# A change to a kernel

A Trainium2 kernel in raw Bass. Each change is traced through the code before it is run; then its result is given, and at the end why.

## The inputs

From the reference program:

~~~python
kernel_name = 'mk_vit_tower_cls_d4_tok_img768_r4_af86bf'
~~~

The reference program's inputs, by name, type and shape:

~~~text
x: float32 [64, 64, 64, 3]
cls_tok: float32 [1, 1, 192]
L0_tok_W: float32 [768, 192]
L0_tok_b: float32 [192]
L0_tok_pos_emb: float32 [16, 192]
L0_attn_qkv_w: float32 [576, 192]
L0_attn_qkv_b: float32 [576]
L0_attn_proj_w: float32 [192, 192]
L0_attn_proj_b: float32 [192]
L0_attn_q_norm_w: float32 [16]
L0_attn_k_norm_w: float32 [16]
L0_ffn_norm1_w: float32 [192]
L0_ffn_w_qkv: float32 [192, 1152]
L0_ffn_w_out: float32 [768, 192]
L0_ffn_norm2_w: float32 [192]
L0_ffn_w_router: float32 [192, 16]
L0_ffn_w_gate_up: float32 [16, 192, 768]
L0_ffn_w_down: float32 [16, 384, 192]
L1_attn_A_real: float32 [192, 64]
L1_attn_A_imag: float32 [192, 64]
L1_attn_B_mat: float32 [192, 64]
L1_attn_C_mat: float32 [192, 64]
L1_attn_log_delta: float32 [192]
L1_ffn_w1: float32 [768, 192]
L1_ffn_b1: float32 [768]
L1_ffn_alpha_w1: float32 [768]
L1_ffn_alpha_a1: float32 [192]
L1_ffn_w2: float32 [192, 768]
L1_ffn_b2: float32 [192]
L1_ffn_alpha_w2: float32 [192]
L1_ffn_alpha_a2: float32 [768]
L2_attn_qkv_w: float32 [576, 192]
L2_attn_qkv_b: float32 [576]
L2_attn_qkv_B: float32 [576, 192]
L2_attn_proj_w: float32 [192, 192]
L2_attn_proj_b: float32 [192]
L2_attn_proj_B: float32 [192, 192]
L2_ffn_moe0_W1: float32 [192, 768]
L2_ffn_moe0_b1: float32 [768]
L2_ffn_moe0_W2: float32 [768, 192]
L2_ffn_moe0_b2: float32 [192]
L2_ffn_A1_W: float32 [5, 192, 768]
L2_ffn_A1_b: float32 [5, 768]
L2_ffn_A2_W: float32 [5, 768, 192]
L2_ffn_A2_b: float32 [5, 192]
L2_ffn_G_W: float32 [6, 192, 2]
L2_ffn_mids: int32 [64]
L3_attn_sp_w: float32 [16, 192]
L3_attn_sp_b: float32 [16]
L3_attn_in_w: float32 [576, 192]
L3_attn_in_b: float32 [576]
L3_attn_out_w: float32 [192, 192]
L3_attn_out_b: float32 [192]
L3_attn_qw: float32 []
L3_ffn_Wg: float32 [192, 4]
L3_ffn_bg: float32 [4]
L3_ffn_W1: float32 [4, 192, 768]
L3_ffn_b1: float32 [4, 768]
L3_ffn_W2: float32 [4, 768, 192]
L3_ffn_b2: float32 [4, 192]
~~~

## The kernel

This version passes the check below. Parts that the changes do not touch are left out, as marked.

~~~python
from contextlib import ExitStack
import numpy as np
import concourse.bass as bass
from concourse import mybir
from concourse.alu_op_type import AluOpType as ALU
F32 = mybir.dt.float32
BF16 = mybir.dt.bfloat16
I32 = mybir.dt.int32
U32 = mybir.dt.uint32
ACT = mybir.ActivationFunctionType
AX_X = mybir.AxisListType.X
B = 64
NP = 16
N = NP + 1
T = B * N
D = 192
HD = 96
HN = 12
HW = 16
HH = HN // 2
NC = 4
IC = B // NC
CW = IC * N
GI = 8
GPC = IC // GI
NG = B // GI
GW = GI * N
SLOT = 32
# ... lines 29 to 46 left out
class Env:
# ... lines 48 to 59 left out
    def idle_products(self, n, bank, width=512):
        for _ in range(n):
            self.nc.tensor.matmul(self.ps[bank][:, 0:width], self.ident, self.con[:, 0:width], start=True, stop=True)
# ... lines 63 to 75 left out
def cols(env, name):
    a, n = COLS[name]
    return env.vec[:, a:a + n]
def chunk(ap3, c):
    return ap3[:, :, c * CW:(c + 1) * CW]
class Norm:
    def __init__(self, env, name, x, done, counts, var_banks=(1,) * NC, left=0):
        self.env, self.x, self.done, self.counts, self.var_banks = env, x, done, counts, list(var_banks)
# ... lines 84 to 92 left out
    def mean(self, pe, c):
# ... lines 94 to 101 left out
        nc, env = self.env.nc, self.env
# ... lines 103 to 105 left out
    def centre(self, dve, c):
        nc, env = self.env.nc, self.env
        dve.wait_ge(self.mean_ready, c + 1)
        nc.vector.tensor_tensor(chunk(self.x, c), chunk(env.h, c), env.ps[self.mean_bank][0:HD, None, 0:CW].broadcast_to([HD, 2, CW]),
                                ALU.subtract).then_inc(self.centred, 1)
    def square(self, act, c):
        nc, env = self.env.nc, self.env
        act.wait_ge(self.centred, c + 1)
        if c >= 2:
            act.wait_ge(self.var_ready, c - 1)
        nc.scalar.activation(env.sq[:, c % 2], chunk(self.x, c), ACT.Square).then_inc(self.squared, 1)
    def var(self, pe, c):
        nc, env = self.env.nc, self.env
# ... lines 119 to 126 left out
    def rstd(self, act, c):
        nc, env = self.env.nc, self.env
        act.wait_ge(self.var_ready, c + 1)
        if c >= 2:
            act.wait_ge(self.ready, c - 1)
        nc.scalar.activation(env.rs[:, c % 2], env.ps[self.var_banks[c]][0:HD, 0:CW], ACT.Ln, bias=env.ln_eps[0:HD, :]).then_inc(self.log_var, 1)
        act.wait_ge(self.log_var, c + 1)
        nc.scalar.activation(env.rs[:, c % 2], env.rs[:, c % 2], ACT.Exp, scale=-0.5).then_inc(self.rstd_ready, 1)
    def scale(self, dve, c):
        nc, env = self.env.nc, self.env
        dve.wait_ge(self.rstd_ready, c + 1)
        nc.vector.tensor_tensor(chunk(self.x, c), chunk(self.x, c), env.rs[:, c % 2, None, :].broadcast_to([HD, 2, CW]),
                                ALU.mult).then_inc(self.ready, 1)
# ... lines 140 to 146 left out
class Weights:
    def __init__(self, env, region, name, dram):
        self.env, self.region, self.name, self.dram = env, region, name, dram
        self.allocate()
    def sb(self, n, shape, dt=F32):
        return self.region.enter_context(self.env.nc.sbuf_tensor(f"{self.name}_{n}", shape, dt))
# ... lines 153 to 245 left out
class Response:
    def __init__(self, env, region, dram):
        nc = env.nc
        def sb(n, shape):
            return region.enter_context(nc.sbuf_tensor("response_" + n, shape, F32))
        self.env, self.prm_dram, self.steps = env, dram["prm"], 0
# ... lines 252 to 357 left out
    def sum_up(self, dve):
        dve.wait_ge(self.ready, 1)
        self.env.nc.vector.reduce_sum(self.env.taps[:], self.y[:], AX_X)
def stage_tokens(env, patches, w, pos, response, ahead=()):
    nc = env.nc
    with ExitStack() as ctx:
# ... lines 364 to 371 left out
        ln = Norm(env, "tok_ln", env.x, placed, [2 * (c + 1) for c in range(NC)], var_banks=(1, 2, 3, 1), left=1)
# ... lines 373 to 418 left out
        def _(dve):
# ... lines 420 to 425 left out
            for c in range(NC):
                for m in range(2):
                    dve.wait_ge(embedded, 2 * c + m + 1)
                    src = env.ps[2 * c + m][0:HD, 0:IC * NP].rearrange("p (i n) -> p i n", n=NP)
# ... lines 430 to 452 left out
def stage_narrow_attention(env, name, weights, rms=False, quantum=False, response=None, ahead=(), before=None, left=0, first_rms=None, router=None):
    nc = env.nc
    x, ps = env.x, env.ps
    HP = HN + 1 if quantum else HN
    with ExitStack() as ctx:
# ... lines 458 to 470 left out
        pt = sb("pt", [N * HH, 2, 4, 128])
# ... lines 472 to 474 left out
        ct = sb("ct", [128, 2, 2, D])
# ... lines 476 to 478 left out
        xt_ready, xt_taken = sem("xt_ready"), sem("xt_taken")
        qk_evicted, k_spread = sem("qk_evicted"), [sem("k0_spread"), sem("k1_spread")]
        vt_zero, v_padded, v_taken, v_written, v_in = sem("vt_zero"), sem("v_padded"), sem("v_taken"), sem("v_written"), [sem("v0_in"), sem("v1_in")]
        qk_ready = qk_evicted
        if rms:
            rsq = sb("rsq", [HD, 2, CW])
            rrs = sb("rrs", [HD, 2, CW])
            head_sq, head_ms, head_log, head_rstd, head_scaled = (
                sem(n) for n in ("head_squared", "head_ms", "head_log", "head_rstd", "head_scaled"))
            qk_ready = head_scaled
        if quantum:
# ... lines 490 to 496 left out
            gated_b = sb("gated_b", [HD, 2, 2])
            gated_mask = sb("gated_mask", [128, 4])
            tiny = sb("tiny", [128, 2])
            (s_proj, s_taken, s_squared, s_norm, s_factor, s_scaled, ov_squared, fid_ready, spread, qt_ready, qt_moved, gate_step) = (
                sem(n) for n in (
                    "s_proj", "s_taken", "s_squared", "s_norm", "s_factor", "s_scaled", "overlap_squared", "fidelity_ready",
# ... lines 503 to 508 stand in the diff
        ln = Norm(env, name + "_ln", x, added, [2 * (c + 1) for c in range(NC)], var_banks=(0,) * NC, left=left)
        L = NC - 1
        if first_rms is not None:
            first_rms.bank, first_rms.ready_src = ps[3], ln.ready
        carried = range(before.kept, NC) if before is not None else ()
# ... lines 514 to 516 left out
        NT = 4
        @block.sync
        def _(sp):
            def write_values(c):
                rows = v_rows[c, 0:2 * CW].rearrange("(a t) d -> t a d", a=2)
                for u in range(2):
                    sp.wait_ge(v_taken, 2 * c + 1)
                    sp.dma_start(rows[128 * u:128 * (u + 1)], vtok[:, c % 2, u * D:(u + 1) * D].rearrange("p (a d) -> p a d", a=2)).then_inc(v_written, 16)
                for a in range(2):
                    sp.wait_ge(v_taken, 2 * c + 2)
                    sp.dma_start(rows[256:CW, a], vtok[SLOT * (a + 1) - (CW - 256):SLOT * (a + 1), c % 2, 2 * D:2 * D + HD]).then_inc(v_written, 16)
            def read_values(c):
# ... lines 529 to 531 left out
                else:
                    sp.wait_ge(ctx_ready, GPC * (c - 1))
                for h in range(HH):
                    sp.dma_start(vt_rows[h::HH, c % 2, :, h * HW:(h + 1) * HW],
                                 bass.AP(v_rows.tensor, c * (2 * CW + 1) * HD + h * HW, [[HD, N + 1], [N * HD, 2 * IC], [1, HW]])).then_inc(v_in[c % 2], 16)
# ... lines 537 to 548 left out
        def _(pe):
# ... lines 550 to 558 left out
            def project_k(c):
                for m in range(2):
# ... lines 561 to 568 stand in the diff
                if c in carried:
                    pe.wait_ge(before.ready, c + 1)
# ... lines 571 to 579 stand in the diff
                        nc.tensor.matmul(v_bank[:, u * D:(u + 1) * D], tokens, wqkv[:, a, 2 * D:3 * D], start=a == 0, stop=a == 1)
                for a in range(2):
                    tokens = chunk(x, c)[:, a, CW - SLOT:CW]
                    for m in range(2):
                        last = nc.tensor.matmul(v_bank[SLOT * m:SLOT * (m + 1), 2 * D:2 * D + HD], tokens,
                                                wqkv[:, a, 2 * D + m * HD:2 * D + (m + 1) * HD], start=a == 0, stop=a == 1)
                last.then_inc(v_proj, 1)
            def states():
                for m in range(2):
                    for a in range(2):
                        for c in range(NC):
                            last = nc.tensor.matmul(ps[4 + m][SLOT * c:SLOT * (c + 1), 0:CW], wsp[:, a, m * SLOT:(m + 1) * SLOT],
                                                    chunk(x, c)[:, a], start=a == 0, stop=a == 1)
                    last.then_inc(s_proj, 1)
            def state_norms():
                pe.wait_ge(s_taken, 2)
                pe.wait_ge(s_squared, 1)
# ... lines 597 to 609 stand in the diff
                for a in range(2):
                    pe.wait_ge(k_spread[a], c + 1)
                if g >= 2:
                    pe.wait_ge(shifted, g - 1)
# ... lines 614 to 616 left out
                for i in range(GI):
                    i16 = (g % GPC) * GI + i
                    for a in range(2):
                        o = (i // 4) * HN * N + a * HH * N
                        last = nc.tensor.matmul(bank[SLOT * (i % 4):SLOT * (i % 4 + 1), o:o + HH * N],
# ... lines 622 to 628 stand in the diff
                    o = 2 * HN * N + (i // 4) * 2 * N
                    last = nc.tensor.matmul(bank[SLOT * (i % 4):SLOT * (i % 4 + 1), o:o + 2 * N],
                                            st[SLOT * c:SLOT * (c + 1), 0, i16 * N:i16 * N + SLOT], st[SLOT * c:SLOT * (c + 1), :, i16 * N:(i16 + 1) * N],
                                            start=True, stop=True)
                last.then_inc(scored, 1)
# ... lines 634 to 640 stand in the diff
                        last = nc.tensor.transpose(ps[6][0:4 * N, (2 * f + a) * HD:(2 * f + a + 1) * HD],
                                                   x[:, a, o:o + 4 * N], env.ident[0:HD, 0:HD])
# ... lines 643 to 656 stand in the diff
                c = g // GPC
# ... lines 658 to 671 stand in the diff
            def turn_fidelities(c):
                pe.wait_ge(spread, 2 * GPC * (c + 1))
                if c:
                    pe.wait_ge(ln.log_var, c)
                for g in range(GPC):
                    for f in range(2):
                        o = (2 * g + f) * 128
                        last = nc.tensor.transpose(ps[0][0:4 * N, o:o + QR],
                                                   px[0:QR, g, f].rearrange("p i k -> p (i k)"), env.ident[0:QR, 0:QR])
# ... lines 681 to 694 stand in the diff
                pe.wait_ge(ctx_evicted, 2 * GPC * (c + 1))
                for m in range(2):
# ... lines 697 to 705 left out
                    if quantum:
                        pe.wait_ge(qt_moved, c + 1)
                        pe.wait_ge(xt_taken, GPC * (c + 1))
                    for f in range(2 * GPC if quantum else 0):
                        last = nc.tensor.matmul(to[0:HD, f * 4 * N:(f + 1) * 4 * N], xt[:, f // 2, f % 2, m],
                                                qt[:, f // 2, f % 2].rearrange("p (i n) -> p i n", n=SLOT)[:, :, 0:N],
                                                start=False, stop=f == 2 * GPC - 1)
                    last.then_inc(o_proj, 1)
# ... lines 714 to 792 stand in the diff
                if router is None:
                    env.idle_products(1, 2)
                else:
                    pe.wait_ge(router.small_in, 48)
                    pe.wait_ge(ln.ready, L)
# ... lines 798 to 804 left out
        def _(act):
            pre = name
            def take(c, t):
# ... lines 808 to 810 left out
                if c >= 2:
                    if is_k:
                        act.wait_ge(k_spread[m], c - 1)
                    else:
                        act.wait_ge(scored, GPC * (c - 1))
                dst = (k if is_k else q)[:, c % 2, m, 0:CW]
                bias = cols(env, pre + ("_kb" if is_k else "_qb"))[0:HD, m:m + 1]
                nc.scalar.activation(dst, ps[2 + m][0:HD, 0:CW], ACT.Identity, bias=bias).then_inc(qk_evicted, 1)
                if rms:
                    act.wait_ge(qk_evicted, n + 1)
                    if n >= 2:
                        act.wait_ge(head_ms, n - 1)
                    nc.scalar.activation(rsq[:, n % 2], dst, ACT.Square).then_inc(head_sq, 1)
            def take_states():
                for m in range(2):
                    act.wait_ge(s_proj, m + 1)
                    nc.scalar.activation(st[:, m, 0:CW], ps[4 + m][:, 0:CW], ACT.Identity,
                                         bias=cols(env, name + ("_spb", "_spbx")[m])).then_inc(s_taken, 1)
                act.wait_ge(s_taken, 1)
                nc.scalar.activation(ssq[:], st[:, 0, 0:CW], ACT.Square).then_inc(s_squared, 1)
            def take_norms(n):
# ... lines 832 to 838 left out
            def square_overlaps(g):
# ... lines 840 to 842 left out
                nc.scalar.activation(osq[:, g % 2].rearrange("p f e k -> p (f e k)"), ps[4 + g % 2][:, 2 * HN * N:2 * HN * N + 4 * N],
                                     ACT.Square, scale=HW ** 0.25).then_inc(ov_squared, 1)
            def head_rms(t):
# ... lines 846 to 852 stand in the diff
                act.wait_ge(v_proj, c + 1)
                if c >= 2:
                    act.wait_ge(v_written, 64 * (c - 1))
                nc.scalar.activation(vtok[:, c % 2, 0:2 * D], v_bank[:, 0:2 * D], ACT.Copy).then_inc(v_taken, 1)
                nc.scalar.activation(vtok[0:64, c % 2, 2 * D:2 * D + HD], v_bank[0:64, 2 * D:2 * D + HD], ACT.Copy).then_inc(v_taken, 1)
            def take_inputs(g):
                act.wait_ge(xt_ready, g + 1)
                if g >= 2:
                    act.wait_ge(o_proj, 2 * (g // GPC))
                nc.scalar.activation(xt[:, g % 2].rearrange("p f a d -> p (f a d)"), ps[6][0:4 * N, 0:4 * HD],
                                     ACT.Copy).then_inc(xt_taken, 1)
            def exponent(g):
                act.wait_ge(shifted, g + 1)
                nc.scalar.activation(p[:, g % 2], p[:, g % 2], ACT.Exp, scale=HW ** -0.5).then_inc(expd, 1)
            def take_weights(g):
# ... lines 868 to 874 stand in the diff
                    act.wait_ge(o_proj, 2 * c)
                nc.scalar.activation(qt[:, :, :, 0:QR], ps[0][0:4 * N, :].rearrange("p (g f q) -> p g f q", g=GPC, f=2)[:, :, :, 0:QR],
                                     ACT.Copy).then_inc(qt_moved, 1)
            def take_context(g):
                c = g // GPC
                act.wait_ge(ct_turned, g + 1)
                if c >= 2:
                    act.wait_ge(o_proj, 2 * (c - 1))
# ... lines 883 to 889 stand in the diff
            if quantum:
                act.wait_ge(gate_in, 16)
                nc.scalar.activation(gate[:, 0:1], gate[:, 0:1], ACT.Exp, scale=-1.0).then_inc(gate_step, 1)
# ... lines 893 to 977 stand in the diff
        @block.gpsimd
# ... lines 979 to 989 left out
        def _(dve):
            V = nc.vector
            def head_scale(c, t):
                n, m = NT * c + t, t % 2
                dst = (k if t < 2 else q)[:, c % 2, m, 0:CW]
                dve.wait_ge(head_rstd, n + 1)
                wcol = cols(env, name + ("_kn" if t < 2 else "_qn"))[0:HD, 0:1]
                V.scalar_tensor_tensor(dst, dst, wcol, rrs[:, n % 2], ALU.mult, ALU.mult).then_inc(head_scaled, 1)
            def spread_keys(c, a):
                dve.wait_ge(qk_ready, NT * c + a + 1)
                if c >= 2:
                    dve.wait_ge(scored, GPC * (c - 1))
                V.tensor_tensor(kx[:, c % 2, a].rearrange("p i (k h) -> p i k h", h=HH),
                                k[:, c % 2, a].rearrange("p (i k) -> p i k", k=N)[:, :, :, None].broadcast_to([HD, IC, N, HH]),
                                env.head_mask[:, None, None, :].broadcast_to([HD, IC, N, HH]), ALU.mult).then_inc(k_spread[a], 1)
            def add(c):
                for m in range(2):
                    dve.wait_ge(o_proj, 2 * c + m + 1)
                    hc = chunk(env.h, c)[:, m]
                    V.scalar_tensor_tensor(hc, ps[1 - m][0:HD, 0:CW], ob[:, m:m + 1], hc,
                                           ALU.add, ALU.add).then_inc(added, 1)
            def shift(g):
# ... lines 1012 to 1028 left out
                V.tensor_tensor(pg, ps[4 + g % 2][:, 0:PC].rearrange("p (j k h) -> p j k h", j=4, h=HH),
                                mx[:, g % 2, 0:4 * HH].rearrange("p (j h) -> p j h", h=HH)[:, :, None, :].broadcast_to([128, 4, N, HH]),
                                ALU.subtract).then_inc(shifted, 1)
            def total(g):
                dve.wait_ge(expd, g + 1)
                V.reduce_sum(sm[:, g % 2, 0:4 * HH].rearrange("p (j h) -> p j h", h=HH),
                             p[:, g % 2, 0:PC].rearrange("p (j k h) -> p j h k", j=4, h=HH), AX_X).then_inc(summed, 1)
                if quantum:
                    V.reduce_sum(sm[:, g % 2, 4 * HH:], p[:, g % 2, PC:].rearrange("p (f k) -> p f k", k=N), AX_X).then_inc(summed, 1)
# ... lines 1038 to 1040 left out
                if quantum:
                    if g >= 2:
                        dve.wait_ge(qt_ready, g // GPC)
                    for f in range(2):
                        V.scalar_tensor_tensor(px[:, g % 2, f], p[:, g % 2, None, PC + f * N:PC + (f + 1) * N].broadcast_to([128, 4, N]),
                                               sm[:, g % 2, 4 * HH + f:4 * HH + f + 1], gated_mask[:, :, None].broadcast_to([128, 4, N]),
                                               ALU.mult, ALU.mult).then_inc(spread, 1)
            def scale_context(g):
                dve.wait_ge(ctx_ready, g + 1)
# ... lines 1050 to 1056 stand in the diff
                dve.wait_ge(s_factor, 4)
                V.tensor_tensor(st[:, 0, 0:CW], st[:, 0, 0:CW], srs[:], ALU.mult).then_inc(s_scaled, 1)
                dve.wait_ge(s_taken, 2)
                V.scalar_tensor_tensor(st[:, 1, 0:CW], st[:, 1, 0:CW], env.conj[:, 0:1], srs[:], ALU.mult, ALU.mult)\
                    .then_inc(s_scaled, 1)
            if quantum:
# ... lines 1063 to 1068 left out
                V.tensor_scalar(gate[:, 1:2], gate[:, 0:1], -1.0, 1.0, ALU.mult, ALU.add).then_inc(gate_step, 1)
                dve.wait_ge(gate_step, 4)
# ... lines 1071 to 1125 stand in the diff
                ln.scale(dve, L)
        return ln
class Rms:
    def __init__(self, env, name, src, dst, w, bank, ready_src=None, per_chunk=1, early=False):
        self.bank = env.ps[bank]
        new_sem = env.handed_sem if early else env.sem
        self.env, self.src, self.dst, self.w, self.ready_src, self.per_chunk = env, src, dst, w, ready_src, per_chunk
# ... lines 1133 to 1137 left out
    def square(self, act, c):
        nc, env = self.env.nc, self.env
        if self.ready_src is not None:
            act.wait_ge(self.ready_src, self.per_chunk * (c + 1))
        if c >= 2:
            act.wait_ge(self.mean_ready, c - 1)
        nc.scalar.activation(self.sq[:, c % 2], chunk(self.src, c), ACT.Square).then_inc(self.squared, 1)
    def mean(self, pe, c):
        nc, env = self.env.nc, self.env
# ... lines 1147 to 1152 left out
    def factor(self, act, c):
        nc, env = self.env.nc, self.env
# ... lines 1155 to 1160 left out
    def scale(self, dve, c):
        nc = self.env.nc
        dve.wait_ge(self.factor_ready, c + 1)
        for a in range(2):
            nc.vector.scalar_tensor_tensor(chunk(self.dst, c)[:, a], chunk(self.src, c)[:, a], self.w[0:HD, a:a + 1],
                                           self.rs[:, c % 2], ALU.mult, ALU.mult).then_inc(self.ready, 1)
def stage_wide_attention(env, name, weights, n1, before, router, ahead=()):
    nc = env.nc
    x, x2, ps = env.x, env.x2, env.ps
    JQ = QH // 2
    R = JQ * N
    KC = KVH * N
    KS = KVH * SLOT
    TQK = JQ + KVH
    NT = TQK + 2
    RB = 4
    with ExitStack() as ctx:
# ... lines 1178 to 1192 left out
        pt = sb("pt", [KS, 2, 2, GI, R])
# ... lines 1194 to 1196 left out
        L = NC - 1
        n1.bank, n1.ready_src = ps[0], before.ready
        before.mean_bank = before.var_banks[L] = 1
# ... lines 1200 to 1203 left out
        scored, masked, maxed, shifted, expd, summed, inverted, normed = (
# ... lines 1205 to 1217 left out
        def _(pe):
# ... lines 1219 to 1237 left out
            def scores(g):
# ... lines 1239 to 1261 left out
            def weigh(g, u):
# ... lines 1263 to 1278 left out
            def project_out(c, parts):
# ... lines 1280 to 1337 left out
        def _(act):
            def take(c, t):
# ... lines 1340 to 1353 left out
            def take_values(g):
                n = fill_of(g, 0)
                act.wait_ge(filled, n + 1)
                if g >= 2:
                    act.wait_ge(filled, fill_of(g - 2, 6) + 1)
                nc.scalar.activation(vt[:, g % 2].rearrange("p i d -> p (i d)"), ps[6 + n % 2][0:KS, 0:GI * WD], ACT.Copy).then_inc(moved, 1)
            def exponent(g):
                act.wait_ge(shifted, g + 1)
                nc.scalar.activation(s[:], s[:], ACT.Exp, scale=WD ** -0.5).then_inc(expd, 1)
# ... lines 1363 to 1435 left out
        def _(dve):
# ... lines 1437 to 1456 left out
            def shift(g):
# ... lines 1458 to 1519 left out
def stage_routed_ffn(env, name, router, experts, src, E, K, TL, norm_out, load_experts=False, out=None):
    nc = env.nc
    ps = env.ps
# ... lines 1523 to 1532 left out
    with ExitStack() as ctx:
# ... lines 1534 to 1541 left out
        before = sb("before", [RT, NR + 1, E])
# ... lines 1543 to 1556 left out
        if top2:
# ... lines 1558 to 1562 left out
            spare = xtok[:, 1].rearrange("p t d -> p (t d)")
# ... lines 1564 to 1585 left out
        ln = Norm(env, name + "_ln", env.x, added, [-(-(c + 1) * CW // RT) for c in range(NC)], var_banks=(1, 6, 7, 1), left=2 if norm_out else 0)
# ... lines 1587 to 1988 left out
            def add(t):
                dve.wait_ge(out_turned, t + 1)
                hc = env.h[:, :, t * RT:t * RT + rows(t)]
                V.tensor_tensor(hc, hc, ps[2 + t % 4][0:HD, 0:2 * RT].rearrange("p (a r) -> p a r", a=2)[:, :, 0:rows(t)], ALU.add)\
                    .then_inc(added, 1)
# ... lines 1994 to 2013 left out
def stage_convolution(env, name, quant, before, ahead=()):
    nc = env.nc
    x, ps = env.x, env.ps
# ... lines 2017 to 2020 left out
    with ExitStack() as ctx:
# ... lines 2022 to 2034 left out
        ln = Norm(env, name + "_ln", x, final, [2 * (c + 1) for c in range(NC)], var_banks=(1, 4, 5, 6))
# ... lines 2036 to 2043 left out
        def _(pe):
# ... lines 2045 to 2055 left out
            def turn_weights(n):
# ... lines 2057 to 2096 left out
        def _(act):
# ... lines 2098 to 2100 left out
            def take_weights(n):
                which, a, f0, count = turns[n]
                act.wait_ge(quant_step, n + 1)
                if which == 0:
                    nc.scalar.activation(q1[:, a, f0 * 128:(f0 + count) * 128], ps[2 + n % 2][0:HD, 0:count * 128], ACT.Copy).then_inc(turned, 1)
                else:
                    nc.scalar.activation(q2[:, f0:f0 + count].rearrange("p f d -> p (f d)"), ps[2 + n % 2][:, 0:count * D], ACT.Copy).then_inc(turned, 1)
# ... lines 2108 to 2149 left out
            def add(c):
                dve.wait_ge(conv_ready, c + 1)
                hc = chunk(env.h, c)[:, 0]
                V.tensor_tensor(hc, hc, ps[4 + c][0:HD, 0:CW], ALU.add).then_inc(final, 1)
                hl = env.h4[:, 1, c * IC:(c + 1) * IC, J1:]
                V.tensor_tensor(hl, hl, ps[4 + c][0:HD, CW:CW + LATE].rearrange("p (b n) -> p b n", b=IC), ALU.add).then_inc(final, 1)
# ... lines 2156 to 2205 left out
    x, ps = env.x, env.ps
# ... lines 2207 to 2221 left out
        ln = Norm(env, name + "_ln", x, added, [2 * (c + 1) for c in range(NC)], var_banks=(3, 6, 7, 3), left=1)
# ... lines 2223 to 2319 left out
            def add(c):
                dve.wait_ge(biased, 2 * (c + 1))
                for m in range(2):
                    dve.wait_ge(down_ready, 2 * c + m + 1)
                    hm = chunk(env.h, c)[:, m]
                    V.scalar_tensor_tensor(hm, ps[4 + m][0:HD, 0:CW], s2[:, m:m + 1], hm, ALU.mult, ALU.add).then_inc(added, 1)
# ... lines 2326 to 2344 left out
def stage_class_ffn(env, name, weights, before, ahead=()):
    nc = env.nc
    x, ps = env.x, env.ps
# ... lines 2348 to 2353 left out
    XW = NCLS * B
    with ExitStack() as ctx:
# ... lines 2356 to 2371 left out
        ln = Norm(env, name + "_ln", x, pair_added, [4] * NC, var_banks=(1, 4, 5, 6))
        L = NC - 1
        before.var_banks[L] = 1
# ... lines 2375 to 2455 left out
        def _(act):
# ... lines 2457 to 2469 left out
            for e, (member, pos) in enumerate(ups):
                w = B * len(range(NCLS)[pos])
                for f in range(NF):
                    act.wait_ge(up_ready, n + 1)
                    nc.scalar.activation(hx[:, member, f, pos], ps[2 + n % 2][:, 0:w].rearrange("p (n b) -> p n b", b=B), ACT.Gelu,
                                         bias=cols(env, f"{name}_eb1{e}")[:, f:f + 1]).then_inc(gelu_ready, 1)
# ... lines 2476 to 2548 left out
    head_mean = np.zeros((128, HD), np.float32)
    head_mean[:HD] = (f[:, None] // HW == f[None] // HW) / HW
    ident = np.eye(128, dtype=np.float32)
# ... lines 2552 to 2581 left out
        env = Env(nc, ctx)
        env.h = env.sb("h", [HD, 2, T])
        env.h4 = env.h[:, :, :].rearrange("p a (b n) -> p a b n", n=N)
        env.x = env.sb("x", [HD, 2, T])
        env.x2 = env.sb("x2", [HD, 2, T])
        env.taps = env.sb("taps", [HD, 2, N])
        env.sq = env.sb("ln_sq", [HD, 2, 2, CW])
        env.rs = env.sb("ln_rs", [HD, 2, CW])
        env.ln_eps = env.sb("ln_eps", [128, 1])
        env.rms_eps = env.sb("rms_eps", [128, 1])
        env.vec = env.sb("vec", [128, d["vec"].shape[1]])
        env.vec_dram = d["vec"]
        env.vec_in = env.keep_sem("vec_in")
        env.con = env.sb("con", [128, con_n])
        env.con_dram = d["con"]
        env.con_in = env.keep_sem("con_in")
# ... lines 2598 to 2600 left out
        env.mean_w, env.head_mask, env.head_mean, env.ident = con("mean_w", HD), con("head_mask", HD), con("head_mean", HD), con("ident", 128)
        env.ones, env.image_mask, env.conj = con("ones", 128), con("image_mask", 128), con("conj", 128)
        env.slot_sum = con("slot_sum", 128)
        env.earlier, env.valid, env.tile_no = con("earlier", 128), con("valid", 128), con("tile_no", 128)
        env.row_no, env.slot_no, env.expert_no = con("row_no", 128), con("slot_no", 128), con("expert_no", 128)
        env.lane_no = con("lane_no", 128)
        env.same_tile, env.same_expert = con("same_tile", 128), con("same_expert", 128)
        env.x_rows = {"moe": nc.dram_tensor("moe_x_rows", (1 + T, D), F32).ap(),
                      "f3": nc.dram_tensor("f3_x_rows", (1 + T, 2 * D), F32).ap()}
        env.y_rows = nc.dram_tensor("y_rows", (MOE_TILES * 128 + 2 * T, D), F32).ap()
        env.row_zero = env.keep_sem("row_zero")
        env.cos, env.sin, env.causal = con("cos", 128), con("sin", 128), con("causal", QH // 2 * N)
        env.psall = ctx.enter_context(nc.psum_tensor("banks", [128, 8, 512], F32))
        env.ps = [env.psall[:, i, :] for i in range(8)]
# ... lines 2615 to 2677 left out
    for n, src in (("aa1", "alpha_a1"), ("aa2", "alpha_a2")):
# ... lines 2679 to 2691 left out
    more = [("s1_ld", halves(g["L1_attn_log_delta"])), ("f1_b1", tiles(g["L1_ffn_b1"])), ("f1_aw1", tiles(g["L1_ffn_alpha_w1"])),
            ("f1_b2", halves(g["L1_ffn_b2"])), ("f1_aw2", halves(g["L1_ffn_alpha_w2"])),
            ("f2_pb1", tiles(g["L2_ffn_moe0_b1"])), ("f2_pb2", halves(g["L2_ffn_moe0_b2"])),
            ("a3_spb", slots(g["L3_attn_sp_b"])), ("a3_spbx", slots(g["L3_attn_sp_b"][swap]))]
    for e in range(5):
        more += [(f"f2_eb1{e}", tiles(g["L2_ffn_A1_b"][e])), (f"f2_eb2{e}", halves(g["L2_ffn_A2_b"][e]))]
    for n, bias, out in (("a2", g["L2_attn_qkv_b"], g["L2_attn_proj_b"]), ("a3", g["L3_attn_in_b"], g["L3_attn_out_b"])):
# ... lines 2699 to 2724 left out
~~~

## The check

Each version is built for the chip and then run in the instruction-level simulator with its race detector on. The run must end, and the outputs must be finite and agree with the reference within bounds. A version can fail by a data race, a semaphore race, a deadlock, NaN or inf, wrong values, a read of memory that it has not written, or a refusal by the build. The simulator fills memory that was never written with NaN and refuses most reads of bytes that still belong to an earlier tile.

## Change 1, to the kernel above

~~~diff
--- before.py
+++ after.py
@@ -503,6 +503,13 @@
                     "q_spread", "qt_ready", "qt_moved", "gate_step"))
         scored = sem("scored")
         v_bank = ps[6]
+        G = GPC * NC
+        turn_bank = [ps[7]] * (G - 1) + [ps[4]]
+        ctx_bank = [ps[1]] * (G - 1) + [ps[2]]
+        ctx_turn_bank = [ps[7]] * (G - 1) + [ps[5]]
+        spare = 3 if quantum else 6
+        def head_bank(t):
+            return ps[6] if t >= 4 else ps[0] if t % 2 else ps[7]
         maxed, shifted, expd, summed, inverted = (sem(n) for n in ("maxed", "shifted", "expd", "summed", "inverted"))
         pt_ready, pt_evicted, ctx_ready, ct_scaled, ct_turned, ctx_evicted, added = (
             sem(n) for n in ("pt_ready", "pt_evicted", "ctx_ready", "ct_scaled", "ct_turned", "ctx_evicted", "added"))
@@ -561,8 +568,8 @@
                     if c >= 1:
                         pe.wait_ge(qk_evicted, NT * (c - 1) + 2 + m + 1)
                     project(c, 1, k_proj, m)
-            def project_q(c):
-                for m in range(2):
+            def project_q(c, halves=(0, 1)):
+                for m in halves:
                     pe.wait_ge(qk_evicted, NT * c + m + 1)
                     project(c, 0, q_proj, m)
             def values(c):
@@ -571,9 +578,9 @@
                 if c >= 1:
                     pe.wait_ge(v_taken, 2 * c)
                 if c >= 2 and quantum:
-                    pe.wait_ge(xt_taken, 2 * (c - 2) + 1)
+                    pe.wait_ge(xt_taken, 2 * (c - 1))
                 elif c >= 2 and rms:
-                    pe.wait_ge(head_log, NT * (c - 1) + 2)
+                    pe.wait_ge(head_log, NT * c)
                 for u in range(2):
                     for a in range(2):
                         tokens = chunk(x, c)[:, a, 128 * u:128 * (u + 1)]
@@ -597,13 +604,13 @@
                 nc.tensor.matmul(ps[5][:, 0:CW], env.slot_sum, ssq[:], start=True, stop=True).then_inc(s_norm, 1)
             def head_mean_square(t):
                 pe.wait_ge(head_sq, t + 1)
-                if t == 0:
-                    pe.wait_ge(v_taken, 4)
-                elif t % NT == 2 and NT < t < NT * (NC - 1):
-                    pe.wait_ge(v_taken, 2 * (t // NT + 2))
-                if t > 0:
+                if t >= NT and t % NT == 0:
+                    pe.wait_ge(v_taken, 2 * min(t // NT + 1, NC))
+                if t >= NT:
                     pe.wait_ge(head_log, t)
-                nc.tensor.matmul(ps[6][0:HD, 0:CW], env.head_mean, rsq[:, t % 2], start=True, stop=True).then_inc(head_ms, 1)
+                elif t >= 2:
+                    pe.wait_ge(head_log, t - 1)
+                nc.tensor.matmul(head_bank(t)[0:HD, 0:CW], env.head_mean, rsq[:, t % 2], start=True, stop=True).then_inc(head_ms, 1)
             def scores(g):
                 c = g // GPC
                 pe.wait_ge(qk_ready, NT * c + NT)
@@ -622,7 +629,7 @@
                                                 q[:, c % 2, a, i16 * N:i16 * N + SLOT], kx[:, c % 2, a, i16, :],
                                                 start=True, stop=True)
                 if quantum and g == 0:
-                    env.idle_products(2, 7)
+                    env.idle_products(1, 7)
                     pe.wait_ge(s_scaled, 2)
                 for i in range(GI if quantum else 0):
                     i16 = (g % GPC) * GI + i
@@ -634,7 +641,8 @@
             def turn_inputs(g):
                 if g >= 1:
                     pe.wait_ge(xt_taken, g)
-                pe.wait_ge(v_taken, 2 * min(g // 2 + 2 + g % 2, NC))
+                if g % 2 == 0:
+                    pe.wait_ge(v_taken, 2 * min(g // 2 + 2, NC))
                 for f in range(2):
                     for a in range(2):
                         o = (g * GI + 4 * f) * N
@@ -643,14 +651,16 @@
                 last.then_inc(xt_ready, 1)
             def turn_weights(g):
                 pe.wait_ge(expd, g + 1)
-                if g % 2:
+                if g == G - 1:
+                    pe.wait_ge(shifted, g)
+                elif g % 2:
                     pe.wait_ge(pt_evicted, g)
                 elif g:
                     pe.wait_ge(ctx_evicted, 2 * g)
                 for f in range(2):
                     for a in range(2):
                         j = 2 * f + a
-                        last = nc.tensor.transpose(ps[7][0:HH * N, j * 128:(j + 1) * 128],
+                        last = nc.tensor.transpose(turn_bank[g][0:HH * N, j * 128:(j + 1) * 128],
                                                    p[:, g % 2, j * HH * N:(j + 1) * HH * N], env.ident)
                 last.then_inc(pt_ready, 1)
             def weigh(g):
@@ -658,14 +668,16 @@
                 pe.wait_ge(pt_evicted, g + 1)
                 if g % GPC == 0:
                     pe.wait_ge(v_in[c % 2], 16 * HH * (c // 2 + 1))
-                if g >= 1:
+                if g == G - 1:
+                    pe.wait_ge(qk_evicted, NT * NC)
+                elif g >= 1:
                     pe.wait_ge(ct_scaled, g)
                 if g >= 1 and g % GPC == 0:
                     pe.wait_ge(added, 2 * (g // GPC - 1) + 1)
                 for i in range(GI):
                     for a in range(2):
                         o = (i // 4) * D + a * HD
-                        last = nc.tensor.matmul(ps[1][SLOT * (i % 4):SLOT * (i % 4 + 1), o:o + HD],
+                        last = nc.tensor.matmul(ctx_bank[g][SLOT * (i % 4):SLOT * (i % 4 + 1), o:o + HD],
                                                 pt[:, g % 2, 2 * (i // 4) + a, SLOT * (i % 4):SLOT * (i % 4 + 1)],
                                                 vt[:, c % 2, a, (g % GPC) * GI + i, :], start=True, stop=True)
                 last.then_inc(ctx_ready, 1)
@@ -681,14 +693,16 @@
                 last.then_inc(qt_ready, 1)
             def turn_context(g):
                 pe.wait_ge(ct_scaled, g + 1)
-                if g % GPC == 0:
-                    pe.wait_ge(pt_evicted, g + 2)
+                if g == G - 1:
+                    pe.wait_ge(shifted, G)
+                elif g % GPC == 0:
+                    pe.wait_ge(pt_evicted, g + (1 if g == G - GPC else 2))
                 else:
                     pe.wait_ge(ctx_evicted, 2 * g)
                 for f in range(2):
                     for a in range(2):
                         j = 2 * a + f
-                        last = nc.tensor.transpose(ps[7][0:HD, j * 128:(j + 1) * 128], ct[:, g % 2, f, a * HD:(a + 1) * HD], env.ident)
+                        last = nc.tensor.transpose(ctx_turn_bank[g][0:HD, j * 128:(j + 1) * 128], ct[:, g % 2, f, a * HD:(a + 1) * HD], env.ident)
                 last.then_inc(ct_turned, 1)
             def project_out(c):
                 pe.wait_ge(wo_in, 32 if quantum else 16)
@@ -714,79 +728,98 @@
             pe.wait_ge(w_in, 16)
             if quantum:
                 pe.wait_ge(wo_in, 32)
+            if quantum:
+                states()
             values(0)
             if quantum:
-                states()
+                state_norms()
             project_k(0)
-            values(1)
-            for c in carried:
-                before.mean(pe, c)
-            if quantum:
-                env.idle_products(1, 7)
-                state_norms()
-            project_q(0)
-            for c in carried:
-                before.var(pe, c)
+            project_q(0, (0,))
             if rms:
                 head_mean_square(0)
+            project_q(0, (1,))
+            if rms:
                 head_mean_square(1)
+            values(1)
             if rms:
                 head_mean_square(2)
+                env.idle_products(1, 4)
                 head_mean_square(3)
-            env.idle_products(5 if rms else 2 if before is None else 1, 7)
+                env.idle_products(2, 4)
+                for c in carried:
+                    before.mean(pe, c)
             scores(0)
-            if rms:
-                env.idle_products(1, 7)
+            if not rms:
+                for c in carried:
+                    before.mean(pe, c)
             scores(1)
-            for c in range(NC):
-                more = c + 1 < NC
-                if more:
-                    project_k(c + 1)
-                elif first_rms is not None:
-                    first_rms.mean(pe, 0)
-                else:
-                    env.idle_products(2, 2)
+            for c in range(NC - 1):
+                project_k(c + 1)
+                if c == 0:
+                    for b in carried:
+                        before.var(pe, b)
                 if quantum:
                     turn_inputs(2 * c)
                 turn_weights(2 * c)
-                if rms and more:
+                if rms:
                     head_mean_square(NT * (c + 1))
-                if more:
-                    project_q(c + 1)
-                elif first_rms is not None:
-                    first_rms.mean(pe, 1)
-                else:
-                    env.idle_products(2, 2)
+                project_q(c + 1)
                 weigh(2 * c)
-                if rms and more:
+                if rms:
                     head_mean_square(NT * (c + 1) + 1)
                 turn_weights(2 * c + 1)
                 if c >= 1:
                     ln.mean(pe, c - 1)
-                if c + 2 < NC:
+                else:
+                    env.idle_products(1, 0, 256)
+                if rms:
+                    head_mean_square(NT * (c + 1) + 2)
+                elif quantum:
+                    turn_inputs(2 * c + 1)
+                elif c + 2 < NC:
                     values(c + 2)
-                elif not more:
-                    env.idle_products(1, 2)
-                if rms and more:
-                    head_mean_square(NT * (c + 1) + 2)
-                if quantum:
-                    turn_inputs(2 * c + 1)
+                else:
+                    pe.wait_ge(v_taken, 2 * NC)
+                    env.idle_products(2, 6)
                 turn_context(2 * c)
                 weigh(2 * c + 1)
-                if rms and more:
+                if rms:
                     head_mean_square(NT * (c + 1) + 3)
+                if rms or quantum:
+                    if c + 2 < NC:
+                        values(c + 2)
+                    elif first_rms is not None:
+                        first_rms.mean(pe, 0)
+                        env.idle_products(1, 2)
+                    else:
+                        pe.wait_ge(qk_evicted, NT * NC)
+                        env.idle_products(2, spare)
                 if c >= 1:
                     ln.var(pe, c - 1)
-                if more:
-                    scores(2 * c + 2)
+                scores(2 * c + 2)
                 turn_context(2 * c + 1)
                 if quantum:
                     turn_fidelities(c)
-                if more:
-                    scores(2 * c + 3)
-                else:
-                    env.idle_products(2, 2)
+                scores(2 * c + 3)
                 project_out(c)
+            if quantum:
+                turn_inputs(2 * L)
+            turn_weights(2 * L)
+            turn_weights(2 * L + 1)
+            ln.mean(pe, L - 1)
+            weigh(2 * L)
+            if quantum:
+                turn_inputs(2 * L + 1)
+            weigh(2 * L + 1)
+            if first_rms is not None:
+                first_rms.mean(pe, 1)
+            ln.var(pe, L - 1)
+            turn_context(2 * L)
+            turn_context(2 * L + 1)
+            if quantum:
+                turn_fidelities(L)
+            env.idle_products(1, spare)
+            project_out(L)
             if not left:
                 env.idle_products(1, 2)
                 ln.mean(pe, L)
@@ -846,7 +879,7 @@
                 act.wait_ge(head_ms, t + 1)
                 if t >= 2:
                     act.wait_ge(head_scaled, t - 1)
-                nc.scalar.activation(rrs[:, t % 2], ps[6][0:HD, 0:CW], ACT.Ln, bias=env.rms_eps[0:HD, :]).then_inc(head_log, 1)
+                nc.scalar.activation(rrs[:, t % 2], head_bank(t)[0:HD, 0:CW], ACT.Ln, bias=env.rms_eps[0:HD, :]).then_inc(head_log, 1)
                 act.wait_ge(head_log, t + 1)
                 nc.scalar.activation(rrs[:, t % 2], rrs[:, t % 2], ACT.Exp, scale=-0.5).then_inc(head_rstd, 1)
             def take_values(c):
@@ -868,7 +901,7 @@
                 act.wait_ge(pt_ready, g + 1)
                 if g >= 2:
                     act.wait_ge(ctx_ready, g - 1)
-                nc.scalar.activation(pt[:, g % 2].rearrange("p a b -> p (a b)"), ps[7][0:HH * N, 0:512], ACT.Copy).then_inc(pt_evicted, 1)
+                nc.scalar.activation(pt[:, g % 2].rearrange("p a b -> p (a b)"), turn_bank[g][0:HH * N, 0:512], ACT.Copy).then_inc(pt_evicted, 1)
             def take_fidelities(c):
                 act.wait_ge(qt_ready, c + 1)
                 if c >= 1:
@@ -883,7 +916,7 @@
                 for a in range(2):
                     o = (g % GPC) * GW
                     bias, scale = (gated_b[:, 0, a:a + 1], gate[0:HD, 1:2]) if quantum else (cols(env, pre + "_vb")[0:HD, a:a + 1], 1.0)
-                    src = ps[7][0:HD, 256 * a:256 * (a + 1)].rearrange("p (i s) -> p i s", s=SLOT)[:, :, 0:N]
+                    src = ctx_turn_bank[g][0:HD, 256 * a:256 * (a + 1)].rearrange("p (i s) -> p i s", s=SLOT)[:, :, 0:N]
                     nc.scalar.activation(cx[:, c % 2, a, o:o + GW].rearrange("p (i n) -> p i n", n=N), src, ACT.Identity,
                                          bias=bias, scale=scale).then_inc(ctx_evicted, 1)
             act.preload_act_table_set("natural_log_exp_and_others")
@@ -893,85 +926,97 @@
             act.wait_ge(pad_zero, 3 if quantum else 1)
             if quantum:
                 act.wait_ge(gate_step, 5)
+            if quantum:
+                take_states()
             take_values(0)
             if quantum:
-                take_states()
-            for t in range(2):
-                take(0, t)
-                if t == 0:
-                    take_values(1)
-                if quantum:
-                    take_norms(t)
+                take_norms(0)
+            take(0, 0)
+            if quantum:
+                take_norms(1)
+            take(0, 1)
+            if quantum:
+                take_norms(2)
             if rms:
-                before.square(act, L)
-                take(0, 2)
                 head_rms(0)
-                take(0, 3)
+            take(0, 2)
+            if quantum:
+                take_norms(3)
+            if rms:
                 head_rms(1)
-                before.rstd(act, L)
+            take(0, 3)
+            if rms:
                 head_rms(2)
                 head_rms(3)
-            else:
-                for c in carried:
-                    before.square(act, c)
-                for t in range(2, 4):
-                    take(0, t)
-                    if quantum:
-                        take_norms(t)
-                for c in carried:
-                    before.rstd(act, c)
+            take_values(1)
             if quantum:
                 square_overlaps(0)
             exponent(0)
+            for c in carried:
+                before.square(act, c)
             if quantum:
                 square_overlaps(1)
-            for c in range(NC):
-                more = c + 1 < NC
-                if more:
-                    take(c + 1, 0)
-                    take(c + 1, 1)
-                elif first_rms is not None:
-                    first_rms.square(act, 0)
-                    first_rms.square(act, 1)
+            for c in range(NC - 1):
+                take(c + 1, 0)
+                take(c + 1, 1)
+                if c == 0:
+                    for b in carried:
+                        before.rstd(act, b)
                 if quantum:
                     take_inputs(2 * c)
                 take_weights(2 * c)
-                if rms and more:
+                if rms:
                     head_rms(NT * (c + 1))
-                if not more and first_rms is not None:
-                    first_rms.factor(act, 0)
                 exponent(2 * c + 1)
-                if more:
-                    take(c + 1, 2)
-                if rms and more:
+                take(c + 1, 2)
+                if rms:
                     head_rms(NT * (c + 1) + 1)
-                if more:
-                    take(c + 1, 3)
+                take(c + 1, 3)
                 take_weights(2 * c + 1)
-                if not more and first_rms is not None:
-                    first_rms.factor(act, 1)
-                if c + 2 < NC:
+                if not rms and not quantum and c + 2 < NC:
                     take_values(c + 2)
+                if first_rms is not None and c == NC - 2:
+                    first_rms.square(act, 0)
                 if c >= 1:
                     ln.square(act, c - 1)
-                if rms and more:
+                if rms:
                     head_rms(NT * (c + 1) + 2)
                 if quantum:
                     take_inputs(2 * c + 1)
                 take_context(2 * c)
-                if rms and more:
+                if rms:
                     head_rms(NT * (c + 1) + 3)
+                if (rms or quantum) and c + 2 < NC:
+                    take_values(c + 2)
                 if c >= 1:
                     ln.rstd(act, c - 1)
-                if quantum and more:
+                if quantum:
                     square_overlaps(2 * c + 2)
                 take_context(2 * c + 1)
                 if quantum:
                     take_fidelities(c)
-                if more:
-                    exponent(2 * c + 2)
-                if quantum and more:
+                exponent(2 * c + 2)
+                if quantum:
                     square_overlaps(2 * c + 3)
+                if first_rms is not None and c == NC - 2:
+                    first_rms.factor(act, 0)
+            exponent(2 * L + 1)
+            if quantum:
+                take_inputs(2 * L)
+            take_weights(2 * L)
+            take_weights(2 * L + 1)
+            ln.square(act, L - 1)
+            if quantum:
+                take_inputs(2 * L + 1)
+            if first_rms is not None:
+                first_rms.square(act, 1)
+            take_context(2 * L)
+            take_context(2 * L + 1)
+            if quantum:
+                take_fidelities(L)
+            ln.rstd(act, L - 1)
+            if first_rms is not None:
+                first_rms.factor(act, 1)
             if not left:
                 ln.square(act, L)
                 ln.rstd(act, L)
@@ -1050,7 +1095,7 @@
                 if g >= 2:
                     dve.wait_ge(ct_turned, g - 1)
                 V.tensor_tensor(ct[:, g % 2].rearrange("p f (h d) -> p f h d", d=HW),
-                                ps[1][:, 0:2 * D].rearrange("p (f h d) -> p f h d", f=2, d=HW),
+                                ctx_bank[g][:, 0:2 * D].rearrange("p (f h d) -> p f h d", f=2, d=HW),
                                 sm[:, g % 2, 0:4 * HH].rearrange("p (f h) -> p f h", f=2)[:, :, :, None].broadcast_to([128, 2, HN, HW]),
                                 ALU.mult).then_inc(ct_scaled, 1)
             def scale_states():
@@ -1071,55 +1116,62 @@
                 V.tensor_scalar(gated_b[:, 1], cols(env, name + "_ob")[0:HD, :], gate[0:HD, 1:2], None, ALU.mult)
                 V.tensor_scalar(gated_b[:, 0], cols(env, name + "_vb")[0:HD, :], gate[0:HD, 1:2], None, ALU.mult).then_inc(gate_step, 1)
                 dve.wait_ge(gate_step, 5)
+            ob = gated_b[:, 1] if quantum else cols(env, name + "_ob")[0:HD, :]
+            if rms:
+                head_scale(0, 0)
+            spread_keys(0, 0)
+            if rms:
+                head_scale(0, 1)
+            spread_keys(0, 1)
+            if rms:
+                head_scale(0, 2)
+                head_scale(0, 3)
+            if quantum:
+                scale_states()
+            shift(0)
             for c in carried:
                 before.centre(dve, c)
-            if rms:
-                for t in range(2):
-                    head_scale(0, t)
-            spread_keys(0, 0)
-            spread_keys(0, 1)
-            if rms:
-                for t in range(2, 4):
-                    head_scale(0, t)
-            if quantum:
-                scale_states()
-            for c in carried:
-                before.scale(dve, c)
-            ob = gated_b[:, 1] if quantum else cols(env, name + "_ob")[0:HD, :]
-            shift(0)
-            for c in range(NC):
-                more = c + 1 < NC
+            for c in range(NC - 1):
                 shift(2 * c + 1)
                 if c >= 1:
                     add(c - 1)
-                if response is not None and c == NC - 1:
-                    response.sum_up(dve)
                 total(2 * c)
-                if more and not rms:
+                if not rms:
                     spread_keys(c + 1, 0)
                 total(2 * c + 1)
-                if rms and more:
+                if rms:
                     head_scale(c + 1, 0)
                 scale_context(2 * c)
-                if rms and more:
+                if c == 0:
+                    for b in carried:
+                        before.scale(dve, b)
+                if rms:
                     spread_keys(c + 1, 0)
                     head_scale(c + 1, 1)
-                if more:
-                    spread_keys(c + 1, 1)
-                if not more and first_rms is not None:
-                    first_rms.scale(dve, 0)
-                    first_rms.scale(dve, 1)
+                spread_keys(c + 1, 1)
                 if c >= 1:
                     ln.centre(dve, c - 1)
-                if rms and more:
+                if rms:
                     head_scale(c + 1, 2)
                 scale_context(2 * c + 1)
-                if rms and more:
+                if rms:
                     head_scale(c + 1, 3)
-                if more:
-                    shift(2 * c + 2)
+                shift(2 * c + 2)
                 if c >= 1:
                     ln.scale(dve, c - 1)
+            shift(2 * L + 1)
+            add(L - 1)
+            total(2 * L)
+            total(2 * L + 1)
+            ln.centre(dve, L - 1)
+            scale_context(2 * L)
+            scale_context(2 * L + 1)
+            if response is not None:
+                response.sum_up(dve)
+            ln.scale(dve, L - 1)
+            if first_rms is not None:
+                first_rms.scale(dve, 0)
+                first_rms.scale(dve, 1)
             add(L)
             if not left:
                 ln.centre(dve, L)
~~~

### Trace

1. The hunks in order.
 - Setup: G = 8. `turn_bank`, `ctx_bank` and `ctx_turn_bank` send g = 7 to ps[4], ps[2], ps[5]. `head_bank(t)` gives 7, 0, 7, 0 for t = 0..3, then ps[6]. `spare` is 3 or 6.
 - `project_q` takes halves. `values` waits on `xt_taken` 2(c-1) or `head_log` NT*c.
 - `head_mean_square` and `turn_inputs` get new waits; `scores` keeps one idle product.
 - `turn_weights`, `weigh` and `turn_context` get special cases at g = 7.
 - The PE, ACT and DVE schedules are rewritten with the last chunk peeled. The ACT and DVE helpers read the new banks.

2. `head_mean_square`, t = 0..3. t=0 writes ps[7] with no bank wait beyond `head_sq`. In the prologue ps[7] has no earlier reader on the printed lines; idle products are same-queue TensorE work. t=1 writes ps[0]. Does `before.mean` or `before.var` use ps[0] at that time? Both now come after the four head means. t=2 waits `head_log` 1, so ps[7] has been read; t=3 waits `head_log` 2, which clears ps[0]. `rsq[:, t%2]` is rewritten by ACT after `head_ms` n-1. These close.

3. t = 4 waits `v_taken` 2*min(2,4)=4 and `head_log` 4. `values(1)` sits in ps[6], and `v_taken` 4 means it was read. t=5..7 wait `head_log` t. Then `values(2)` waits `head_log` 8 and `v_taken` 4. t=8 waits `v_taken` 6, and `values(3)` waits `head_log` 12. t=12 waits `v_taken` 8. ps[6] closes for the rms stage.

4. Deadlock test, rms prologue. PE: values(0), project_k(0), q0, hms0, q1, hms1, values(1), hms2, hms3, scores(0). Project q half 0 needs `qk_evicted` 1, half 1 needs 2. ACT: take_values(0), take 0, take 1, head_rms(0), take 2, head_rms(1), take 3, head_rms(2), head_rms(3), take_values(1). hms0 needs `head_sq` 1 from take 0. values(1) waits `v_taken` 2. hms2 needs `head_sq` 3 from take 2, issued after head_rms(0), which needs hms0. take 3 follows head_rms(1), which needs hms1. head_rms(2) waits `head_scaled` 1 and head_rms(3) waits 2; DVE scales 0 and 1 early, and its spreads need only scaled keys. It runs through.

5. `idle_products(1, 4)` and `(2, 4)` write ps[4] before scores(0), on the same engine. In a quantum stage, is rms also set? The call pattern is unseen, though states() uses ps[4], ps[5] and ps[4] is read by take_states; scores(0) waits `qk_ready` 4, after those ACT reads in ACT order. The idle products under rms would concern only an rms stage.

6. Quantum prologue. PE: states(), values(0), state_norms, project_k(0), q0, q1, values(1). ACT: take_states, take_values(0), take_norms(0), take 0, take_norms(1), and so on. state_norms waits `s_taken` 2 and `s_squared` 1, both in take_states; it writes ps[5], already read by m=1 since `s_taken` 2. take_norms is partly unseen; it needs `s_norm` and its own factor steps. The factor count 4 waited by scale_states is met by take_norms(3). scale_states follows spread_keys on DVE, which needs qk_evicted only. take_norms(0..3) may involve reads of ps[5]; scores(1) writes ps[5] after `scores(0)` waited `s_scaled` 2. That closes. `idle_products(1, 7)` at g=0 touches ps[7] with no reader pending.

7. carried `before.mean`. For non-rms it stands after scores(0); for rms before it. ACT: `before.square` comes after exponent(0), and exponent(0) needs shift(0), which needs scores(0). DVE: `before.centre` follows shift(0). PE: `before.var` follows project_k(1). But values(c) and project for c in carried: do they wait on `before.ready`, signalled by `before.scale`?

8. The kept line is in `values`: `if c in carried: pe.wait_ge(before.ready, c + 1)`. `before.scale` now runs in DVE loop c=0 after scale_context(0). Carried is `range(before.kept, NC)`; with left=1 this is chunk 3. Chunk 3's values(3) comes in iteration c=1. In quantum, states() reads `chunk(x, c)` for all four chunks, before any scale of `before`. Is `before` passed with quantum? The old code also ran states() before `before.mean`, with ACT `take_states` before `before.square`, so a quantum stage with carried chunks would be wrong in both. This is unchanged.

9. Does the first projection of chunk 3 come before the wait? project_k(3) occurs at c=2, after values(3) at c=1. In the no-rms no-quantum path values(3) also comes at c=1. project_k(1) and project_k(2) use chunks 1 and 2, not carried if kept = 3. If `before.kept` were 2, values(2) in iteration 0 waits `before.ready`, and project_k(2) follows it; order still holds.

10. `before.rstd`, `before.var` and banks. var writes bank `before.var_banks[3]`, mean bank `before.mean_bank`. The Norm for tok_ln has var_banks ending in 1, the routed FFN's ends in 1, a later one in 3. Its mean bank is unseen. Var in ps[1]: `weigh(0)` at c=0 writes ps[1] afterwards and must wait for ACT's `before.rstd` Ln read. ACT order: take(1,0), take(1,1), before.rstd, take_weights(0). `weigh(0)` waits `pt_evicted` 1, from take_weights(0), which ACT completes after the Ln read; rstd itself waits `log_var` before the Exp. Closed. Mean in ps[1] or another: centre reads it on DVE before var needs squared from centred, so var on the same bank is ordered.

11. If var's bank is ps[3] (a stage with var_banks ending 3): `before.var` then falls between project_k(1), whose m=1 half writes ps[3], and take(1,1). In the old code before.var followed project_q(0), whose reader is ACT `take(0, 3)`. Now project_k(1) m=1 puts data in ps[3], take(1,1) reads it, and PE issues `before.var` directly after. Does anything make PE wait for take(1,1)? var waits `squared`, given by `before.square`, issued on ACT before take(1,0). So nothing orders it. Which stage follows the var_banks=(3,6,7,3) stage?

12. That norm is left=1, in the stage at lines 2206-2344; its successor is unknown, and Python lets a successor override the banks, as `before.mean_bank = before.var_banks[L] = 1` and `before.var_banks[L] = 1` do. Lines 514 to 516, directly after `carried`, may set them too. From the printed names, L2 FFN is the expert FFN (`f2_pb1`, with class FFN taking `before`), and L3 attention is the quantum a3. The class FFN norm has no left, so a3 has nothing carried. The (3,6,7,3) stage has s2 scaling, likely f1 (`f1_aw2`), followed by a2, a narrow attention.

13. Mean bank check. For rms, `before.mean` runs before scores(0) and project_k(1). If it were ps[2] or ps[3], take(0,2)/take(0,3) are known done through head_sq 4. Centre runs on DVE after shift(0), and project_k(1) waits only `qk_evicted`, so mean in ps[2] or ps[3] would also conflict. The old placement, after values(1) and beside project_k's ps[2], already argues that the mean is not ps[2]/ps[3]: old `before.mean` followed project_k(0) with ACT take(0,1) possibly unfinished. Likewise old `before.var` followed project_q(0), whose ps[3] was unread by take(0,3), while old rms ACT placed `before.square` before take(0,2). So var in ps[3] would have raced in the passing code; the bank used there is not ps[3]. This withdraws step 11's suspicion. ps[0] and ps[1] remain. With mean in ps[0]: rms t=3's `head_log` read of ps[0] versus `before.mean` is the question.

14. hms3 writes ps[0]; ACT head_rms(3) reads it. PE then issues two idle products on ps[4] and `before.mean(pe, c)`. Before scores(0), what does PE wait for? What `mean` waits on is long satisfied. If the mean bank is ps[0], it overwrites ps[0] while head_rms(3) may not have started, as that Ln waits `head_ms` 4. The Trainium skill's PSUM page says two engines in one bank and quadrant collide, with no arbitration. Norm's mean bank default is at lines 84 to 92, unseen. Class stages reading x put `n1.bank = ps[0]` and `before.mean_bank = ... 1`, overriding a different default, probably ps[0]; but 514 to 516 may again set it to 1. The narrow attention's own var bank is ps[0] with add reading ps[1] and ps[0]. With a mean in ps[1], nothing in ps[1] precedes it.

15. ln banks in the loop: `idle_products(1, 0, 256)` at c=0 writes ps[0] after weigh(0). Ps[0]'s earlier readers are head_rms(3) or, if there, `before.centre`. weigh(0) waited `pt_evicted` 1, past head_rms(3) on ACT. A centre read of ps[0] precedes square, var and rstd, also before take_weights(0). Closed.

16. Peeled tail. turn_weights(6) waits `ctx_evicted` 12; turn_weights(7) writes ps[4] after `shifted` 7, and scores(6) used ps[4], read by shift(6). In quantum, `square_overlaps(6)` reads ps[4] too; exponent(7), awaited as `expd` 8, follows it on ACT. weigh(7) writes ps[2] after `qk_evicted` 16. turn_context(7) writes ps[5] after `shifted` 8; square_overlaps(7) precedes exponent(7). first_rms.mean(1) uses ps[3]; its second write must await factor(0), inside unseen mean. turn_context(6) on ps[7] waits `ct_scaled` 7, `pt_evicted` 7. Closed. `ln.mean(L-1)` in ps[1] or its own bank, then weigh(6): weigh waits `added` 5 and `ct_scaled` 6. If ln's mean bank were ps[1], centre would read it while weigh(6) overwrites; earlier iterations put ln.mean before turn_context and weigh(2c+1) as well, so the bank is not ps[1] but a bank where add(c-1) was read.

17. That makes the mean bank ps[0] plausible: project_out m=1 writes ps[0], add reads it, ln.mean follows `added`. The head mean in ps[0] is therefore the sharp spot: `before.mean` after hms3 has no printed PE wait for `head_log` 4. The old rms heads used ps[6] only, so this hazard would be new. For the tail, scale_context(6), (7), `ctx_evicted` 14 at turn_context(7) not needed since ps[5]. The ACT order matches PE order: square(L-1) needs centre, which needs total(6), total(7), expd 8; no cycle.

18. Weighing. Nearly every bank closes by a printed wait. The exposed access is `before.mean` after `head_mean_square(3)`: safe if the carried norm's mean bank is ps[1], which the hidden lines after `carried` may set, and racy if ps[0]. `first_rms` had such settings on the printed line beside it, and the wide stage sets both of `before`'s banks to 1. The old weigh(0) order fits ps[1] equally. The printed lines do not show a fault, so the forecast leans to a pass, with a PSUM race in that bank the main alternative.

Verdict before the run: it passes the check (chance of passing: 62 in 100).

### Result

The version deadlocked.

~~~text
DeadlockException: Deadlock detected!
simulate(): machine quiescent with 22 timeline(s) still parked — deadlock:
  core 0 I-8025: parked on SemWait { wait: SyncWait { sync_type: semaphore, id: 158, ant_name: Some("a3_ln_log_var"), wait_mode: sem_ge_imm, wait_value: Some(3), wait_reg: None }, receive_overhead_ns: 29 }
  core 0 I-8284: parked on SemWait { wait: SyncWait { sync_type: semaphore, id: 138, ant_name: Some("a3_qt_ready"), wait_mode: sem_ge_imm, wait_value: Some(4), wait_reg: None }, receive_overhead_ns: 4 }
  core 0 I-8537: parked on SemWait { wait: SyncWait { sync_type: semaphore, id: 159, ant_name: Some("a3_ln_rstd_ready"), wait_mode: sem_ge_imm, wait_value: Some(3), wait_reg: None }, receive_overhead_ns: 7 }
[cut]
~~~

## Trying a fix

The message is cut: three of its 22 parked timelines show, all in stage a3. PE waits for "a3_ln_log_var" 3 in `turn_fidelities(L)`, whose `pe.wait_ge(ln.log_var, c)` has c = 3. ACT waits for "a3_qt_ready" 4, `c + 1` in `take_fidelities(L)`. DVE waits for "a3_ln_rstd_ready" 3 in `ln.scale(dve, L - 1)`. The third `log_var` comes from `ln.rstd(act, L - 1)`, which the peeled ACT tail places after `take_fidelities(L)`; the fourth `qt_ready` comes from the very transposes PE is holding back. That closes a cycle. The loop has `ln.rstd(act, c - 1)` ahead of `take_fidelities(c)`, and the repair tried here restores that order. Dropping the PE wait would be wrong: `ps[0]` is the variance bank that the Ln reads and the transposes overwrite.

~~~diff
--- before.py
+++ after.py
@@ -1013,7 +1013,7 @@
             take_context(2 * L)
             take_context(2 * L + 1)
+            ln.rstd(act, L - 1)
             if quantum:
                 take_fidelities(L)
-            ln.rstd(act, L - 1)
             if first_rms is not None:
                 first_rms.factor(act, 1)
~~~

`ln.rstd(act, L - 1)` needs `var_ready` 3 and `ready` 1. PE issues `ln.var(pe, L - 1)` before both context turns, and DVE gave `ready` 1 in the loop, so ACT passes, `log_var` reaches 3 and `qt_ready` 4 follows. DVE then gets `rstd_ready` 3. Without `quantum` the order is unchanged. What remains is a hidden race or count in the end of stage a3, or in the stages after it, which the deadlock kept from running. Chance of passing: 85 in 100.

The patched version passed the check.

The run confirms that the order cycle at the end of stage a3 is gone and that nothing hidden behind it fails the check; the patched version was not run on a chip. The patch cures the fault and keeps the peeled tail and its new banks. It gives up only the place of ACT's last fidelity copy, which now queues behind the Ln and Exp of `ln.rstd(act, L - 1)`.

## Why change 1 failed

The rule comes from the code's waits: a call that supplies an increment must not stand, on its in-order queue, behind a wait whose own increment needs it. The Trainium skill's PSUM page gives ScalarE a strict FIFO queue. Before the change the fourth trip ran through the loop, where `ln.rstd(act, c - 1)` preceded `take_fidelities(c)` at c = 3 too. A chip would hang as well (not run), since the waits are unsatisfiable.

The trace in hindsight. Step 17 went wrong: "The ACT order matches PE order: square(L-1) needs centre, which needs total(6), total(7), expd 8; no cycle." It followed `ln.square` but never placed `ln.rstd(act, L - 1)` against `take_fidelities(L)`. Step 16 walked the tail and skipped `turn_fidelities(L)`. Listing its conditional wait beside `act.wait_ge(qt_ready, c + 1)` and the new tail order shows the cycle.

Step 4 placed `take_values(1)` last in the ACT prologue, and its conclusion stands: `head_mean_square(2)` and `head_mean_square(3)` do not wait on `v_taken`. Step 18's worry about `before.mean` is not what the run reported; the repair leaves those lines alone and the patched version passed with the race detector on. The lines that choose that norm's mean bank are left out, so the printed code alone does not settle the point. Step 14 placed `n1.bank = ps[0]` in class stages; the line stands in `stage_wide_attention` and sets the bank of `n1`, not the mean bank of `before`.

To carry over. When calls are reordered per engine, as in the peeled last trip of a loop, pair every wait in each helper, conditional ones such as `if c: pe.wait_ge(ln.log_var, c)` included, with the position of its increment on the other queue, and look for two queues that each wait on something behind the other's wait.
